# Masked cross-attention with layer norm and residual, then an int8-quantised feed-forward

A Trainium2 kernel in raw Bass, and a series of changes to it. Each change is traced through the code, then its result is given.

The kernel works through 32 tiles of 128 rows: head steps for tiles 0 to 3, a `Fori` of three trips over eight tiles each, and an unrolled tail for tiles 28 to 31. The sync, tensor, scalar, vector and Pool engines each run their own stream of steps, and counting semaphores awaited through `wait_count`, `wait_dma` and similar helpers order them. Most buffers are rings of two, four or eight slots picked by `slot`, and PSUM banks such as `ps_scores`, `ps_ut` and `ps_ffn` hold matmul and transpose results. Normalised rows, and the probabilities of the middle tiles, go out to DRAM and come back in 32-row blocks so that the vector engine can finish their transposes. The quantised integers are turned by DMA transposes, except for the last three tiles, which the tensor engine turns.

## The inputs

The reference program's inputs, by name, type and shape:

~~~text
x: float32 [8, 512, 512]
ctx_1024: float32 [8, 512, 512]
mask_BxSxS2_fk0: float32 [8, 512, 512]
L0_xattn_weights: float32 [512, 512]
L0_xattn_bias: float32 [512]
L0_ffn_weight_q: int8 [512, 512]
L0_ffn_weight_scale: float32 [512]
L0_ffn_bias: float32 [512]
~~~

## The kernel

This version passes the check below. Parts that the changes do not touch are left out, as marked.

~~~python
from contextlib import ExitStack
import concourse.bass as bass
from concourse import mybir
F32 = mybir.dt.float32
F32R = mybir.dt.float32r
BF16 = mybir.dt.bfloat16
I8 = mybir.dt.int8
I32 = mybir.dt.int32
ALU = mybir.AluOpType
ACT = mybir.ActivationFunctionType
AX_X = mybir.AxisListType.X
P = 128
D = 512
NT = D // P
BLOCK = 32
QUADS = P // BLOCK
BATCHES = 8
ROWS = 512
TILES = BATCHES * ROWS // P
PER_BATCH = ROWS // P
SCORE_DIV = 0.72
LN_EPS = 1e-5
QUANT_EPS = 1e-6
QMAX = 127.0
ROUND_MAGIC = 1.5 * 2.0 ** 23
BODY = 2 * PER_BATCH
PHASE = PER_BATCH
HEAD = -PER_BATCH
LOOP_FIRST = PER_BATCH
LOOPS = (TILES - 2 * PER_BATCH) // BODY
TAIL = LOOP_FIRST + LOOPS * BODY
TAIL_STEPS = PER_BATCH + 2
FILLS = 8
WARM_UPS = 7
BETWEEN = 3
LAST_WARM_UPS = 8
BY_PE_ROWS = 2
SUMS_FROM = PER_BATCH + 1
START_GAP = 96
BY_PE = TAIL + 1
BOUNCED_FROM = PER_BATCH - 1
POOL_LO_FROM = PER_BATCH - 1
LAST = TILES - 1
HALF = D // 2
def exists(base, n):
    return not isinstance(base, int) or 0 <= base + n < TILES
def last_batch(base):
    return isinstance(base, int) and base == TAIL
def in_loop(base):
    return not isinstance(base, int)
def steady(base, d):
    return not isinstance(base, int) or 0 < base + d < TAIL
def slot(n, ring):
    return (PHASE + n) % ring
def wait_count(eng, sem, base, n):
    if isinstance(base, int):
        if base + n > 0:
            eng.wait_ge(sem, base + n)
    else:
        assert LOOP_FIRST + n > 0
        eng.wait_ge(sem, base + n)
def wait_dma(eng, sems, base, n):
    ring = len(sems)
    uses = (PHASE + n) // ring + 1
    eng.wait_ge(sems[slot(n, ring)], base * (16 // ring) + (16 * uses - PHASE * (16 // ring)))
# ... lines 66 to 68 left out
def wait_blocks(eng, sems, base, n):
    eng.wait_ge(sems[slot(n, 2)], base * (8 * QUADS) + 8 * QUADS * (n - n % 2))
# ... lines 71 to 77 left out
def wait_bounced(eng, sems, base, n, dmas=1):
    eng.wait_ge(sems[slot(n, 2)], base * (8 * dmas) + 16 * dmas * ((n - 1) // 2))
# ... lines 80 to 83 left out
def is_middle(base, d):
    return not isinstance(base, int) or base + d == PER_BATCH - 1
# ... lines 86 to 94 left out
def xattn_ffn_kernel(nc, x, ctx_rows, mask, weights, attn_bias, weight_q, weight_scale, ffn_bias, out):
# ... lines 96 to 99 left out
    norm_rows = nc.dram_tensor("norm_rows", [TILES * P, D], F32, kind="Internal").ap()
    prob_rows = nc.dram_tensor("prob_rows", [TILES * P, ROWS], F32, kind="Internal").ap()
    with ExitStack() as stack:
        def sb(name, shape, dt=F32):
            return stack.enter_context(nc.sbuf_tensor(name, shape, dt))
        def bank(name):
            return stack.enter_context(nc.psum_tensor(name, [P, D], F32))
        def sem(name):
            return stack.enter_context(nc.semaphore(name))
        def sems(name, n):
            return [sem(f"{name}{i}") for i in range(n)]
# ... lines 111 to 189 left out
        ps_ut = bank("ps_ut")
        ps_ffn = bank("ps_ffn")
        first_ct_banks = [ps_ct, ps_vw, ps_pt, ps_attn]
        first_vw_banks = [ps_vw, ps_attn, ps_ut, ps_ffn]
        last_attn_banks = [ps_vw, ps_ct]
        last_ffn_banks = [ps_attn, ps_xt]
        last_ut_banks = [ps_ut, ps_pt]
        x_loaded = sems("x_loaded", 8)
        x_blocks_loaded = sems("x_blocks_loaded", 2)
        ctx_loaded = sems("ctx_loaded", 2)
        mask_loaded = sems("mask_loaded", 4)
        out_stored = sems("out_stored", 2)
        last_stored = sem("last_stored")
# ... lines 203 to 287 left out
        def col(tile, n):
            k = slot(n, 4)
            return tile[:, k:k + 1]
# ... lines 291 to 294 left out
        def is_tile(base, n, tile):
            return isinstance(base, int) and base + n == tile
        def ffn_bank(base, n):
            return ps_scores if is_tile(base, n, LAST - 1) else ps_ffn
        def half_of(h):
            return slice(h * HALF, (h + 1) * HALF)
        def flat(ap):
            return ap.rearrange("p t d -> p (t d)")
        def vw_bank(base, n):
            if isinstance(base, int) and base + n < PER_BATCH + 3:
                return ps_vw
            return [ps_vw, ps_ut][slot(n, 2)]
# ... lines 307 to 311 left out
        def _(sp):
            def load_x(tile, k):
                sp.dma_start(x_in[:, k, :], x_rows[bass.ds(tile, P), :]).then_inc(x_loaded[k], 16)
            def load_blocks(into, src, row, n, tiles, loaded):
                k = slot(n, 4)
                rows = src[bass.ds(row, tiles * P), :].rearrange("(a i) d -> i a d", i=BLOCK)
                for b in range(QUADS):
                    blocks = into[b * BLOCK:(b + 1) * BLOCK, k:k + tiles, :]
                    sp.dma_start(blocks.rearrange("i t (a c) -> i (t a) c", a=QUADS),
                                 rows[:, :, b * P:(b + 1) * P]).then_inc(loaded[k // 2], 16)
            def load_rows(base, n, row):
                quads = norm_rows[bass.ds(row, P), :].rearrange("(a i) d -> i a d", i=BLOCK)
                wait_rows(sp, norm_rows_stored, base, n)
                for b in range(QUADS):
                    blocks = x_blocks[b * BLOCK:(b + 1) * BLOCK, slot(n, 4), :]
                    sp.dma_start(blocks.rearrange("i (a c) -> i a c", a=QUADS),
                                 quads[:, :, b * P:(b + 1) * P]).then_inc(x_blocks_loaded[slot(n, 2)], 16)
            def load_mask(tile, k):
                sp.dma_start(mask_in[:, k, :], mask_rows[bass.ds(tile, P), :]).then_inc(mask_loaded[k], 16)
# ... lines 331 to 349 left out
            def load_ffn_constants():
                sp.dma_start(ffn_bias_wide[:, :], ffn_bias.rearrange("(a d) -> a d", a=1).to_broadcast([P, D])) \
                    .then_inc(ffn_bias_loaded, 16)
                sp.dma_start(wscale_wide[:, :], weight_scale.rearrange("(a d) -> a d", a=1).to_broadcast([P, D])) \
                    .then_inc(wscale_loaded, 16)
            def store_probs(base, n, row):
                wait_count(sp, probs_ready, base, n + 1)
                sp.dma_start(prob_rows[bass.ds(row, P), :], probs[:, slot(n, 2), :]) \
                    .then_inc(prob_rows_stored[slot(n, 2)], 16)
            def load_probs(base, n, row):
                quads = prob_rows[bass.ds(row, P), :].rearrange("(a i) d -> i a d", i=BLOCK)
                wait_bounced(sp, prob_rows_stored, base, n)
                for b in range(QUADS):
                    blocks = p_blocks[b * BLOCK:(b + 1) * BLOCK, slot(n, 2), :]
                    sp.dma_start(blocks.rearrange("i (a c) -> i a c", a=QUADS),
                                 quads[:, :, b * P:(b + 1) * P]).then_inc(p_blocks_loaded[slot(n, 2)], 16)
            def turn_integers(base, n):
                wait_count(sp, x1_int_ready, base, n + 1)
                sp.nop(nofuse=True)
                k = slot(n, 2)
                sp.dma_start_transpose(xq_t[:, k, :, :], x1_int[:, k, :]).then_inc(xq_t_turned[k], 16)
            def step(base, d, row):
                bounced = in_loop(base) or is_tile(base, d, TAIL)
                n = d + 1
                if is_tile(base, n, BY_PE_ROWS):
                    sp.wait_ge(w_lo_ready, NT)
                    sp.wait_ge(bias_terms_ready, NT)
                if exists(base, n) and not is_tile(base, n, 1):
                    load_rows(base, n, row + n * P)
                if bounced:
                    store_probs(base, d - 1, row + (d - 1) * P)
                n = d + 4
                if exists(base, n):
                    wait_count(sp, x1_ready, base, n - 8 + 1)
                    load_x(row + n * P, slot(n, 8))
                n = d + 2
                if exists(base, n):
                    wait_count(sp, probs_ready, base, n - 4 + 1)
                    load_mask(row + n * P, slot(n, 4))
                n = d + 4
                if n % 2 == 0 and exists(base, n) and not is_tile(base, n, PER_BATCH) \
                        and not is_tile(base, n, PER_BATCH + 2):
                    wait_count(sp, ct_raw_ready, base, n - 4 + 2 - PER_BATCH)
                    load_blocks(ctx_in, ctx_flat, row + n * P, n, 2, ctx_loaded)
                if is_tile(base, d, 1):
                    load_ffn_constants()
                    sp.wait_ge(wq_rows_ready, 1)
                    for o in range(NT):
                        sp.dma_start_transpose(wq_t[:, :, o * P:(o + 1) * P], wq_rows[:, o, :]) \
                            .then_inc(wq_turned, 16)
                if is_tile(base, d, PER_BATCH - 1):
                    sp.wait_ge(wq_turned, 16 * NT)
                if bounced:
                    load_probs(base, d - 1, row + (d - 1) * P)
                n = d - 3
                if exists(base, n) and (in_loop(base) or base + n < BY_PE):
                    turn_integers(base, n)
                n = d - 4
                if is_tile(base, n, LAST):
                    for h in range(2):
                        sp.wait_ge(last_out_ready, h + 1)
                        sp.dma_start(out_rows[LAST * P:TILES * P, half_of(h)], last_out[:, half_of(h)]) \
                            .then_inc(last_stored, 16)
                elif last_batch(base):
                    wait_count(sp, out_ready, base, n + 1)
                    k = slot(n, 2)
                    sp.dma_start(out_rows[bass.ds(row + n * P, P), :], out_tile[:, k, :]) \
                        .then_inc(out_stored[k], 16)
            for d in range(PER_BATCH, BODY):
                step(HEAD, d, HEAD * P)
            with sp.Fori(0, LOOPS) as pair:
                base = sp.snap(pair * BODY + LOOP_FIRST)
                row = sp.snap(pair * (BODY * P) + LOOP_FIRST * P)
                for d in range(BODY):
                    step(base, d, row)
            for d in range(TAIL_STEPS + 2):
                step(TAIL, d, TAIL * P)
            sp.wait_ge(out_stored[0], 16 * (TILES // 2 + 1))
            sp.wait_ge(out_stored[1], 16 * (TILES // 2))
            sp.wait_ge(last_stored, 2 * 16)
        @block.tensor
        def _(pe):
# ... lines 432 to 434 left out
            def transpose4(bank_, src, done, eye=identity):
                for t in range(NT):
                    last = nc.tensor.transpose(bank_[:, t * P:(t + 1) * P], src[:, t * P:(t + 1) * P], eye[:, :])
                last.then_inc(done, 1)
# ... lines 439 to 497 left out
            def step(base, d):
# ... lines 499 to 510 left out
                        wait_count(pe, ct_lo_ready, base, d + PER_BATCH)
                    wait_count(pe, probs_ready, base, d)
                    product3(ps_scores[:, :], lambda t: xt_hi[:, k, t, :], lambda t: xt_lo[:, k, t, :],
                             lambda t: ct_hi[:, half, t, :], lambda t: ct_lo[:, half, t, :], scores_done)
                def turn_integers(n):
                    if is_tile(base, n, LAST):
                        pe.wait_ge(xq_t_ready, base + n - BY_PE)
                        for h in range(2):
                            pe.wait_ge(last_x1_int_ready, h + 1)
                            for t in range(h * NT // 2, (h + 1) * NT // 2):
                                turned = nc.tensor.transpose(last_ut_banks[h][:, :].bitcast(BF16)[:, t * P:(t + 1) * P],
                                                             x1_int[:, slot(n, 2), t * P:(t + 1) * P],
                                                             identity16[:, :])
                            turned.then_inc(ut_done, 1)
                        return
                    wait_count(pe, x1_int_ready, base, n + 1)
                    if not is_tile(base, n, BY_PE):
                        pe.wait_ge(xq_t_ready, base + n - BY_PE)
                    transpose4(ps_ut[:, :].bitcast(BF16), x1_int[:, slot(n, 2), :], ut_done, identity16)
                def turn_probs(n):
                    wait_count(pe, probs_ready, base, n + 1)
                    if not is_tile(base, n, TAIL):
                        wait_count(pe, pt_lo_ready, base, n)
                    transpose4(ps_pt, probs[:, slot(n, 2), :], pt_done)
# ... lines 535 to 537 left out
                def attend_last(k1, half1):
                    pe.wait_ge(pt_hi_ready, TILES)
                    for h in range(2):
                        into = last_attn_banks[h][:, 0:HALF]
# ... lines 542 to 551 left out
                def attend(n):
# ... lines 553 to 562 left out
                    else:
                        wait_count(pe, x1_ready, base, n if not is_tile(base, n, TAIL) else n - 1)
                    if is_tile(base, n, 0):
                        pe.wait_ge(bias_w_ready, 1)
# ... lines 567 to 569 left out
                def feed_forward(n):
                    if isinstance(base, int) and base + n >= BY_PE:
                        pe.wait_ge(xq_t_ready, base + n + 1 - BY_PE)
                    else:
                        if is_tile(base, n, 0):
                            pe.wait_ge(wq_turned, 16 * NT)
                        wait_dma(pe, xq_t_turned, base, n)
                    if is_tile(base, n, LAST):
                        for h in range(2):
                            for t in range(NT):
                                if t == NT // 2:
                                    pe.wait_ge(xq_t_ready, base + n + 2 - BY_PE)
                                last = nc.tensor.matmul(last_ffn_banks[h][:, 0:HALF], xq_t[:, slot(n, 2), t, :],
                                                        wq_t[:, t, half_of(h)], start=(t == 0), stop=(t == NT - 1))
                            last.then_inc(last_ffn_done, 1)
                        return
                    if not is_tile(base, n, LAST - 1):
                        wait_count(pe, ffn_out_ready, base, n)
# ... lines 588 to 591 left out
                def next_vw(n):
                    wait_count(pe, ct_lo_ready, base, n + 1)
                    if isinstance(base, int) and base + n < PER_BATCH + 3:
                        wait_count(pe, vw_lo_ready, base, n if not is_tile(base, n, PER_BATCH) else d + 1)
                    else:
                        wait_count(pe, vw_lo_ready, base, n - 1)
# ... lines 598 to 643 left out
        def _(act):
# ... lines 645 to 648 left out
            def normalise(base, n):
                k = slot(n, 4)
                wait_count(act, norm1_ready, base, n + 1)
                if exists(base, n - 2) and not is_tile(base, n - 2, 0) and not is_tile(base, n - 2, 1):
                    wait_rows(act, norm_rows_stored, base, n - 2)
                nc.scalar.activation(x_norm[:, slot(n, 2), :], x_in[:, slot(n, 8), :], ACT.Identity,
                                     bias=norm1[:, k, 1:2], scale=norm1[:, k, 0:1]).then_inc(x_norm_ready, 1)
# ... lines 656 to 666 left out
            def store_rows(base, n, row):
                wait_count(act, x_norm_ready, base, n + 1)
                act.dma_start(norm_rows[bass.ds(row, P), :], x_norm[:, slot(n, 2), :]).then_inc(norm_rows_stored[slot(n, 2)], 16)
            def split_x(n, whole):
                nc.scalar.activation(flat(xt_hi[:, slot(n, 2), :, :]), whole, ACT.Copy).then_inc(xt_hi_ready, 1)
            def split_vw(base, n, bank_):
                wait_count(act, vw_done, base, n + 1)
                nc.scalar.activation(vw_hi[:, batch_of(n), slot(n, PER_BATCH), :], bank_[:, :],
                                     ACT.Copy).then_inc(vw_hi_ready, 1)
            act.wait_ge(ones_ready, 1)
            nc.scalar.activation(ones_r[:, :], ones[:, :], ACT.Copy).then_inc(ones_r_ready, 1)
            for t in range(PER_BATCH):
                if t == 1:
# ... lines 680 to 683 left out
                act.wait_ge(first_ct_done, t + 1)
                split_ctx(PER_BATCH + t, first_ct_banks[t][:, :].rearrange("p (t k) -> p t k", t=NT))
            for t in range(NT):
                act.wait_ge(w_loaded[t], 16)
                nc.scalar.activation(w_hi[:, t, :], w_raw[:, t, :], ACT.Copy).then_inc(w_hi_ready, 1)
            normalise(HEAD, PER_BATCH + 1)
            act.wait_ge(bias_terms_ready, NT)
            nc.scalar.activation(bias_terms_hi[:, :], bias_terms[:, :], ACT.Copy).then_inc(bias_hi_ready, 1)
            def step(base, d):
                def clear_integers(n):
                    act.wait_ge(ut_done, base + n + 1 - BY_PE)
                    wait_count(act, ffn_done, base, n - 1)
                    if is_tile(base, n, LAST):
                        for h in range(2):
                            act.wait_ge(ut_done, base + n + 1 + h - BY_PE)
                            nc.scalar.activation(flat(xq_t[:, slot(n, 2), h * NT // 2:(h + 1) * NT // 2, :]),
                                                 last_ut_banks[h][:, :].bitcast(BF16)[:, half_of(h)],
                                                 ACT.Copy).then_inc(xq_t_ready, 1)
                        return
                    nc.scalar.activation(flat(xq_t[:, slot(n, 2), :, :]), ps_ut[:, :].bitcast(BF16)[:, 0:D],
                                         ACT.Copy).then_inc(xq_t_ready, 1)
                def round_integers(n):
                    wait_count(act, neg_gain_ready, base, n + 1)
                    nc.scalar.activation(x1_round[:, slot(n, 2), :], x1_neg[:, slot(n, 2), :], ACT.Identity,
                                         bias=round_magic[:, 0:1], scale=col(neg_gain, n)).then_inc(x1_round_ready, 1)
                def store_integers(n):
                    wait_count(act, x1_round_ready, base, n + 1)
                    if last_batch(base):
                        if base + n - 2 < BY_PE:
                            wait_dma(act, xq_t_turned, base, n - 2)
                        else:
                            act.wait_ge(ut_done, base + n - 1 - BY_PE)
                    nc.scalar.activation(x1_int[:, slot(n, 2), :], x1_round[:, slot(n, 2), :], ACT.Copy,
                                         bias=-ROUND_MAGIC).then_inc(x1_int_ready, 1)
                def split_next_ctx(n):
                    wait_count(act, ct_raw_ready, base, n + 1 - PER_BATCH)
                    split_ctx(n, ct_raw[:, slot(n, 2), :, :])
# ... lines 721 to 731 left out
                def split_bounced_probs(n):
                    wait_count(act, pt_raw_ready, base, n + 1 - BOUNCED_FROM)
                    wait_count(act, attn_done, base, n - 1)
                    nc.scalar.activation(flat(pt_hi[:, slot(n, 2), :, :]), flat(pt_raw[:, :, :]),
                                         ACT.Copy).then_inc(pt_hi_ready, 1)
# ... lines 737 to 790 left out
                    exponentials()
                if is_tile(base, d, 0):
                    normalise(base, d + 2)
                    store_rows(base, d + 2, (base + d + 2) * P)
                    for t in range(2):
                        split_vw(base, d + t, first_vw_banks[t])
                    act.wait_ge(first_xt_done, 2)
                    split_x(d + 1, ps_xt[:, :])
                    split_next_ctx(d + 5)
                elif exists(base, d + 1):
                    split_next_x()
                if summed(base, d + 4):
                    add_up_x(base, d + 4)
# ... lines 804 to 819 left out
                if is_tile(base, d, 0):
                    for t in range(2, PER_BATCH):
                        split_vw(base, d + t, first_vw_banks[t])
                    act.wait_ge(bias_w_done, 1)
                    nc.scalar.activation(bias_w[:, :], ps_attn[:, :], ACT.Copy).then_inc(bias_w_ready, 1)
                if summed(base, d + 4):
                    add_up_squares(base, d + 4)
# ... lines 827 to 830 left out
                if exists(base, d + 3):
                    normalise(base, d + 3)
                if exists(base, d + 4):
                    split_vw(base, d + 4, vw_bank(base, d + 4))
                if exists(base, d + 3):
                    store_rows(base, d + 3, (base + d + 3) * P)
                if is_tile(base, d, 2):
                    round_integers(d - 2)
                    store_integers(d - 2)
            run_steps(act, step)
        @block.vector
        def _(dve):
            def lo_part(lo, whole, hi, ready):
                nc.vector.tensor_tensor(lo, whole, hi.bitcast(F32), ALU.subtract).then_inc(ready, 1)
            def split_x(base, n, whole):
                wait_count(dve, xt_hi_ready, base, n + 1)
                lo_part(flat(xt_lo[:, slot(n, 2), :, :]), whole, flat(xt_hi[:, slot(n, 2), :, :]), xt_lo_ready)
            def turn_x(base, n):
                wait_blocks(dve, x_blocks_loaded, base, n)
                wait_count(dve, xt_lo_pool_ready, base, n - 1 - POOL_LO_FROM)
                turn_blocks(xt_raw[:, slot(n, 2), :, :], x_blocks[:, slot(n, 4), :], xt_raw_ready)
            def turn_blocks(into, blocks, ready):
                nc.vector.transpose(into.rearrange("p t (a i) -> p t a i", a=QUADS),
                                    blocks.rearrange("p (a j t) -> p t a j", a=QUADS, t=NT)).then_inc(ready, 1)
            def split_first_ctx(t):
                dve.wait_ge(ct_hi_ready, t + 1)
# ... lines 857 to 859 left out
            def turn_ctx(base, n):
                wait_pair(dve, ctx_loaded, base, n)
                wait_count(dve, ct_lo_ready, base, n - 1)
                turn_blocks(ct_raw[:, slot(n, 2), :, :], ctx_in[:, slot(n, 4), :], ct_raw_ready)
            def split_vw(base, n, bank_):
                j = slot(n, PER_BATCH)
                wait_count(dve, vw_hi_ready, base, n + 1)
                lo_part(vw_lo[:, batch_of(n), j, :], bank_[:, :], vw_hi[:, batch_of(n), j, :], vw_lo_ready)
# ... lines 868 to 894 left out
            def step(base, d):
                def scale_ffn(n):
                    wait_count(dve, ffn_done, base, n + 1)
                    wait_count(dve, x_scale_ready, base, n + 1)
                    if last_batch(base):
                        wait_count(dve, out_ready, base, n - 1)
                    nc.vector.scalar_tensor_tensor(out=ffn_out[:, slot(n, 2), :], in0=ffn_bank(base, n)[:, :],
                                                   scalar=col(x_scale, n), in1=wscale_wide[:, :], op0=ALU.mult,
                                                   op1=ALU.mult).then_inc(ffn_out_ready, 1)
                def residual(n):
                    wait_count(dve, attn_done, base, n + 1)
# ... lines 906 to 908 left out
                    nc.vector.scalar_tensor_tensor(out=x1[:, slot(n, 2), :], in0=attn_bank(base, n)[:, :],
                                                   scalar=col(inv_sum, n), in1=x_in[:, slot(n, 8), :], op0=ALU.mult,
                                                   op1=ALU.add, accum_out=col(x1_sum, n)).then_inc(x1_ready, 1)
                    wait_count(dve, x1_ready, base, n + 1)
                    nc.vector.tensor_scalar(meanvar2[:, slot(n, 4), 0:1], col(x1_sum, n), 1.0 / D, None,
                                            ALU.mult).then_inc(meanvar2_ready, 1)
                def turn_probs(n):
                    wait_bounced(dve, p_blocks_loaded, base, n, QUADS)
                    turn_blocks(pt_raw[:, :, :], p_blocks[:, slot(n, 2), :], pt_raw_ready)
                def split_bounced_probs(n):
                    wait_count(dve, pt_hi_ready, base, n + 1)
                    lo_part(flat(pt_lo[:, slot(n, 2), :, :]), flat(pt_raw[:, :, :]),
                            flat(pt_hi[:, slot(n, 2), :, :]), pt_lo_ready)
                def highest():
                    wait_count(dve, scores_done, base, d + 1)
                    nc.vector.tensor_reduce(col(neg_max, d), ps_scores[:, :], AX_X, ALU.max,
                                            negate=True).then_inc(neg_max_ready, 1)
                def masked():
                    wait_count(dve, exp_ready, base, d + 1)
                    wait_dma(dve, mask_loaded, base, d)
                    into, exps, mask_tile = probs[:, slot(d, 2), :], ps_scores[:, :], mask_in[:, slot(d, 4), :]
                    if is_middle(base, d):
                        into = into.rearrange("p (c t) -> p t c", t=NT)
                        exps = exps.rearrange("p (t c) -> p t c", t=NT)
                        mask_tile = mask_tile.rearrange("p (t c) -> p t c", t=NT)
                    nc.vector.tensor_tensor(into, exps, mask_tile, ALU.mult).then_inc(probs_ready, 1)
                def invert_sum():
                    nc.vector.reciprocal(col(inv_sum, d), col(prob_sum, d)).then_inc(inv_sum_ready, 1)
                def split_probs(n):
                    wait_count(dve, pt_hi_ready, base, n + 1)
                    lo_part(flat(pt_lo[:, slot(n, 2), :, :]), ps_pt[:, :], flat(pt_hi[:, slot(n, 2), :, :]),
                            pt_lo_ready)
                def largest(n):
                    wait_count(dve, x1_neg_ready, base, n + 1)
                    nc.vector.tensor_reduce(col(abs_max, n), x1_neg[:, slot(n, 2), :], AX_X, ALU.max,
                                            apply_absolute_value=True).then_inc(abs_max_ready, 1)
                def gains(n):
                    wait_count(dve, abs_max_ready, base, n + 1)
                    wait_count(dve, rstd2_ready, base, n + 1)
                    nc.vector.tensor_scalar(col(q_range, n), col(abs_max, n), col(rstd2, n), QUANT_EPS,
                                            ALU.mult, ALU.max).then_inc(q_range_ready, 1)
                    wait_count(dve, q_range_ready, base, n + 1)
                    nc.vector.reciprocal(col(inv_range, n), col(q_range, n)).then_inc(inv_range_ready, 1)
                    nc.vector.tensor_scalar(col(x_scale, n), col(q_range, n), 1.0 / QMAX, None,
                                            ALU.mult).then_inc(x_scale_ready, 1)
                    wait_count(dve, inv_range_ready, base, n + 1)
                    nc.vector.tensor_scalar(col(neg_gain, n), col(inv_range, n), col(rstd2, n), -QMAX,
                                            ALU.mult, ALU.mult).then_inc(neg_gain_ready, 1)
# ... lines 957 to 959 left out
                def residual_last(h):
# ... lines 961 to 966 left out
                    nc.vector.scalar_tensor_tensor(out=x1[:, slot(n, 2), half_of(h)],
                                                   in0=last_attn_banks[h][:, 0:HALF], scalar=col(inv_sum, n),
                                                   in1=x_in[:, slot(n, 8), half_of(h)],
                                                   op0=ALU.mult, op1=ALU.add).then_inc(last_x1_ready, 1)
                    dve.wait_ge(last_x1_ready, h + 1)
                    nc.vector.bn_stats(last_stats2[:, h, :],
                                       x1[:, slot(n, 2), half_of(h)]).then_inc(last_stats2_ready, 1)
                def aggregate_last():
                    n = LAST - TAIL
                    dve.wait_ge(last_stats2_ready, 2)
                    nc.vector.bn_aggr(meanvar2[:, slot(n, 4), :],
                                      last_stats2.rearrange("p h s -> p (h s)")).then_inc(meanvar2_ready, 1)
                def round_last():
                    n = LAST - TAIL
                    dve.wait_ge(neg_gain_ready, TILES)
                    for h in range(2):
                        nc.vector.tensor_scalar(x1_round[:, slot(n, 2), half_of(h)], x1_neg[:, slot(n, 2), half_of(h)],
                                                col(neg_gain, n), ROUND_MAGIC, ALU.mult,
                                                ALU.add).then_inc(last_x1_round_ready, 1)
                        dve.wait_ge(last_x1_round_ready, h + 1)
                        dve.wait_ge(ut_done, TILES - 2 - BY_PE)
                        nc.vector.tensor_scalar(x1_int[:, slot(n, 2), half_of(h)], x1_round[:, slot(n, 2), half_of(h)],
                                                ROUND_MAGIC, None, ALU.subtract).then_inc(last_x1_int_ready, 1)
                def finish_last():
                    n = LAST - TAIL
                    dve.wait_ge(x1_plus_ready, TILES)
                    for h in range(2):
                        dve.wait_ge(last_ffn_done, h + 1)
                        nc.vector.tensor_tensor(last_out[:, half_of(h)], last_ffn_banks[h][:, 0:HALF],
                                                wscale_wide[:, half_of(h)], ALU.mult).then_inc(last_ffn_out_ready, 1)
                        dve.wait_ge(last_ffn_out_ready, h + 1)
                        nc.vector.scalar_tensor_tensor(out=last_out[:, half_of(h)], in0=last_out[:, half_of(h)],
                                                       scalar=col(x_scale, n), in1=last_x1_plus[:, half_of(h)],
                                                       op0=ALU.mult, op1=ALU.add).then_inc(last_out_ready, 1)
                if is_middle(base, d):
                    turn_ctx(base, d + 4)
                    if in_loop(base):
                        gains(d - 3)
                        scale_ffn(d - 4)
                    else:
                        dve.wait_ge(wscale_loaded, 16)
                    highest()
                    turn_x(base, d + 1)
                    masked()
# ... lines 1011 to 1065 left out
                    x_statistics(base, d + 3)
                if is_tile(base, d, 0):
                    x_mean_var(d + 3)
                if exists(base, d):
                    invert_sum()
                if is_tile(base, d, 0):
                    dve.wait_ge(bias_hi_ready, 1)
                    lo_part(bias_terms_lo[:, :], bias_terms[:, :], bias_terms_hi[:, :], bias_lo_ready)
                    for t in range(2):
                        split_vw(base, d + t, first_vw_banks[t])
                    turn_ctx(base, d + 5)
                    split_x(base, d + 1, ps_xt[:, :])
                elif is_tile(base, d, 1):
                    split_x(base, d + 1, flat(xt_raw[:, slot(d + 1, 2), :, :]))
                if is_tile(base, d, 1):
                    x_mean_var(d + 3)
# ... lines 1082 to 1090 left out
                elif last_batch(base) and exists(base, d - 1):
# ... lines 1092 to 1098 left out
                    nc.vector.scalar_tensor_tensor(out=x1[:, slot(n, 2), :], in0=ps_attn[:, :], scalar=col(inv_sum, n),
                                                   in1=x_in[:, slot(n, 8), :], op0=ALU.mult,
                                                   op1=ALU.add).then_inc(x1_ready, 1)
                    wait_count(dve, x1_ready, base, n + 1)
                    nc.vector.bn_stats(stats2[:, slot(n, 4), :], x1[:, slot(n, 2), :]).then_inc(stats2_ready, 1)
                    wait_count(dve, stats2_ready, base, n + 1 - TAIL)
                    nc.vector.bn_aggr(meanvar2[:, slot(n, 4), :], stats2[:, slot(n, 4), :]).then_inc(meanvar2_ready, 1)
                elif exists(base, d - 1):
                    residual(d - 1)
                if exists(base, d) and not is_tile(base, d, LAST):
                    split_probs(d)
                if is_tile(base, d, 0):
                    for t in range(2, PER_BATCH):
                        split_vw(base, d + t, first_vw_banks[t])
                    turn_ctx(base, d + 6)
                elif exists(base, d - 1) and not last_batch(base):
                    largest(d - 1)
                if is_tile(base, d, 2):
                    gains(d - 2)
                if exists(base, d + 4):
                    split_vw(base, d + 4, vw_bank(base, d + 4))
                if is_tile(base, d - 2, LAST):
                    finish_last()
            run_steps(dve, step)
        @block.gpsimd
        def _(pool):
            nc.gpsimd.memset(ones[:, :], 1.0).then_inc(ones_ready, 1)
            nc.gpsimd.memset(identity[:, :], 0.0).then_inc(fills_done, 1)
            nc.gpsimd.memset(minus_half[:, :], -0.5).then_inc(fills_done, 1)
            nc.gpsimd.memset(round_magic[:, :], ROUND_MAGIC).then_inc(fills_done, 1)
            nc.gpsimd.memset(scale1[:, 0:1], -1.0).then_inc(fills_done, 1)
            nc.gpsimd.memset(scale1[:, 1:2], SCORE_DIV ** 2).then_inc(fills_done, 1)
            nc.gpsimd.memset(eps1[:, :], LN_EPS * SCORE_DIV ** 2).then_inc(fills_done, 1)
            nc.gpsimd.memset(eps2[:, :], LN_EPS).then_inc(fills_done, 1)
            nc.gpsimd.memset(sum_scale[:, :], -1.0 / D).then_inc(fills_done, 1)
            pool.wait_ge(fills_done, FILLS)
            nc.gpsimd.affine_select(out=identity[:, :], in_=identity[:, :], compare_op=ALU.not_equal, fill=1.0,
                                    base=0, pattern=[[-1, P]], channel_multiplier=1).then_inc(identity_ready, 1)
            pool.wait_ge(identity_ready, 1)
            for k in range(2):
                nc.gpsimd.memset(stored_start[:, k:k + 1], 0.0).then_inc(out_stored[k], 16)
            nc.gpsimd.tensor_copy(identity16[:, :], identity[:, :]).then_inc(identity16_ready, 1)
            def norm_factors(base, n):
                k = slot(n, 4)
                if in_loop(base) or base + n >= SUMS_FROM:
                    if not in_loop(base):
                        wait_count(pool, x_squares_ready, base, n + 1 - SUMS_FROM)
                    nc.gpsimd.tensor_scalar(col(var_eps1, n), col(x_squares, n), SCORE_DIV ** 2 / D,
                                            LN_EPS * SCORE_DIV ** 2, ALU.mult, ALU.add).then_inc(var_eps1_ready, 1)
                else:
                    wait_count(pool, meanvar1_ready, base, n + 1)
                    nc.gpsimd.tensor_tensor(scaled1[:, k, :], meanvar1[:, k, :], scale1[:, :],
                                            ALU.mult).then_inc(scaled1_ready, 1)
                    wait_count(pool, scaled1_ready, base, n + 1)
                    nc.gpsimd.tensor_tensor(col(var_eps1, n), scaled1[:, k, 1:2], eps1[:, :],
                                            ALU.add).then_inc(var_eps1_ready, 1)
                wait_count(pool, var_eps1_ready, base, n + 1)
                wait_count(pool, x_norm_ready, base, n - 4 + 1)
                nc.gpsimd.tensor_tensor(norm1[:, k, 0:1], col(var_eps1, n), minus_half[:, :],
                                        ALU.pow).then_inc(rstd1_ready, 1)
                wait_count(pool, rstd1_ready, base, n + 1)
                nc.gpsimd.tensor_tensor(norm1[:, k, 1:2], scaled1[:, k, 0:1], norm1[:, k, 0:1],
                                        ALU.mult).then_inc(norm1_ready, 1)
# ... lines 1162 to 1167 left out
            def step(base, d):
                def add_up(n):
                    wait_count(pool, ffn_out_ready, base, n + 1)
                    wait_count(pool, x1_plus_ready, base, n + 1)
                    wait_stored(pool, out_stored, base, n - 2)
                    nc.gpsimd.tensor_tensor(out_tile[:, slot(n, 2), :], ffn_out[:, slot(n, 2), :],
                                            x1_plus[:, slot(n, 2), :], ALU.add).then_inc(out_ready, 1)
                def split_next_ctx(n):
                    j = slot(n, PER_BATCH)
                    wait_count(pool, ct_hi_ready, base, n + 1)
                    nc.gpsimd.tensor_tensor(ct_lo[:, batch_of(n), :, j * P:(j + 1) * P], ct_raw[:, slot(n, 2), :, :],
                                            ct_hi[:, batch_of(n), :, j * P:(j + 1) * P].bitcast(F32),
                                            ALU.subtract).then_inc(ct_lo_ready, 1)
# ... lines 1181 to 1192 left out
                def add_bias():
                    wait_dma(pool, x_loaded, base, d)
                    if is_tile(base, d, 0):
                        pool.wait_ge(bias_w_ready, 1)
                    wait_count(pool, x_norm_ready, base, d + 1)
                    nc.gpsimd.tensor_tensor(x_in[:, slot(d, 8), :], x_in[:, slot(d, 8), :], bias_w[:, :],
                                            ALU.add).then_inc(x_plus_ready, 1)
                def inverse_deviation(n):
                    if isinstance(base, int) and base + n >= TAIL:
                        wait_count(pool, meanvar2_ready, base, n + 1)
                    else:
                        wait_count(pool, x1_squares_ready, base, n + 1)
                    nc.gpsimd.tensor_tensor(col(var_eps2, n), meanvar2[:, slot(n, 4), 1:2], eps2[:, :],
                                            ALU.add).then_inc(var_eps2_ready, 1)
                    wait_count(pool, var_eps2_ready, base, n + 1)
                    nc.gpsimd.tensor_tensor(col(rstd2, n), col(var_eps2, n), minus_half[:, :],
                                            ALU.pow).then_inc(rstd2_ready, 1)
                def add_ffn_bias(n):
                    if is_tile(base, n, 0):
                        pool.wait_ge(ffn_bias_loaded, 16)
                    into = x1_plus[:, slot(n, 2), :]
                    if is_tile(base, n, LAST):
                        into = last_x1_plus
                        pool.wait_ge(last_x1_ready, 2)
                    else:
                        wait_count(pool, x1_ready, base, n + 1)
                        if last_batch(base):
                            wait_count(pool, out_ready, base, n - 1)
                    nc.gpsimd.tensor_tensor(into, x1[:, slot(n, 2), :], ffn_bias_wide[:, :],
                                            ALU.add).then_inc(x1_plus_ready, 1)
# ... lines 1223 to 1256 left out
                    inverse_deviation(d - 3)
                if last_batch(base) and exists(base, d + 1):
                    split_next_x()
                if exists(base, d):
                    add_bias()
                if is_tile(base, d, 1):
                    add_ffn_bias(d - 1)
                elif is_tile(base, d, 2):
                    inverse_deviation(d - 2)
                    add_ffn_bias(d - 1)
                if last_batch(base) and exists(base, d - 1):
                    add_up(d - 4)
                    add_ffn_bias(d - 2)
                    if is_tile(base, d - 1, TAIL):
                        inverse_deviation(d - 2)
# ... lines 1272 to 1278 left out
_INS = ['x', 'ctx_1024', 'mask_BxSxS2_fk0', 'L0_xattn_weights', 'L0_xattn_bias', 'L0_ffn_weight_q',
        'L0_ffn_weight_scale', 'L0_ffn_bias']
def kernel(**inputs):
# ... lines 1282 to 1287 left out
    for name in _INS:
# ... lines 1289 to 1292 left out
        args.append(nc.dram_tensor(f"in_{name}_dram", a.shape, _mybir.dt.from_np(a.dtype), kind="ExternalInput").ap())
    shape = arrays["in_x_dram"].shape
    args.append(nc.dram_tensor("out_0_dram", shape, _mybir.dt.from_np(_np.dtype("float32")),
# ... lines 1296 to 1300 left out
~~~

## The check

Each version is built for the chip and then run in the instruction-level simulator with its race detector on. The run must end, and the outputs must be finite and agree with the reference within bounds. A version can fail by a data race (a PSUM bank conflict among them), a semaphore race, a deadlock, NaN or inf, wrong values, a read of memory that it has not written, or a refusal by the build. The simulator fills memory that was never written with NaN and refuses most reads of bytes that still belong to an earlier tile.

## Change 1, to the kernel above

~~~diff
--- before.py
+++ after.py
@@ -914,7 +914,9 @@
                                             ALU.mult).then_inc(meanvar2_ready, 1)
                 def turn_probs(n):
                     wait_bounced(dve, p_blocks_loaded, base, n, QUADS)
-                    turn_blocks(pt_raw[:, :, :], p_blocks[:, slot(n, 2), :], pt_raw_ready)
+                    nc.vector.transpose(pt_raw.rearrange("p t (a i) -> p t a i", a=QUADS),
+                                        p_blocks[:, slot(n, 2), :].rearrange("p (a t j) -> p t a j", a=QUADS, t=NT)) \
+                        .then_inc(pt_raw_ready, 1)
                 def split_bounced_probs(n):
                     wait_count(dve, pt_hi_ready, base, n + 1)
                     lo_part(flat(pt_lo[:, slot(n, 2), :, :]), flat(pt_raw[:, :, :]),
@@ -928,9 +930,9 @@
                     wait_dma(dve, mask_loaded, base, d)
                     into, exps, mask_tile = probs[:, slot(d, 2), :], ps_scores[:, :], mask_in[:, slot(d, 4), :]
                     if is_middle(base, d):
-                        into = into.rearrange("p (c t) -> p t c", t=NT)
-                        exps = exps.rearrange("p (t c) -> p t c", t=NT)
-                        mask_tile = mask_tile.rearrange("p (t c) -> p t c", t=NT)
+                        into = into.rearrange("p (b t j) -> p t b j", b=QUADS, t=NT)
+                        exps = exps.rearrange("p (t b j) -> p t b j", b=QUADS, t=NT)
+                        mask_tile = mask_tile.rearrange("p (t b j) -> p t b j", b=QUADS, t=NT)
                     nc.vector.tensor_tensor(into, exps, mask_tile, ALU.mult).then_inc(probs_ready, 1)
                 def invert_sum():
                     nc.vector.reciprocal(col(inv_sum, d), col(prob_sum, d)).then_inc(inv_sum_ready, 1)
~~~

For the middle tiles, `masked()` now writes `probs` columns in `(b t j)` order instead of `(c t)`, and the vector engine's `turn_probs` reads `p_blocks` in `(a t j)` order. Two things are to be checked: whether the column order written to `probs` is undone by the reads of `p_blocks` so `pt_raw` is unchanged, and whether `is_middle` selects exactly the tiles bounced through `prob_rows`.

`masked()` splits `into` as `(b t j)` and `exps` and `mask_tile` as `(t b j)`, so score column 128t + 32b + j lands in `probs` column 128b + 32t + j. `load_probs` takes row 32a + i, columns 128b to 128b + 127, to partition 32b + i at offset 128a. Offset 128a + 32t + j of that partition therefore holds score column 128t + 32b + j. The read `(a t j)` addresses exactly that offset, and the vector transpose, which the Trainium skill's VectorE page limits to 32×32 blocks, exchanges i and j. The result is `pt_raw[32b + j, t, 32a + i]`, the place that the old `(c t)` order filled with c = 32b + j.

`is_middle` holds for every loop step, tiles 4 to 27, and for `base + d == PER_BATCH - 1`, tile 3. `bounced` holds in the loop and at `TAIL` and handles tile d - 1: bases 4, 12 and 20 give tiles 3 to 26, and step 28 gives tile 27. Both sets are 3 to 27. One transpose still raises `pt_raw_ready` and one multiply `probs_ready`.

Verdict: it passes the check.

Result: the version passed the check.

## Change 2, to the kernel above

~~~diff
--- before.py
+++ after.py
@@ -992,12 +992,12 @@
                     dve.wait_ge(x1_plus_ready, TILES)
                     for h in range(2):
                         dve.wait_ge(last_ffn_done, h + 1)
-                        nc.vector.tensor_tensor(last_out[:, half_of(h)], last_ffn_banks[h][:, 0:HALF],
-                                                wscale_wide[:, half_of(h)], ALU.mult).then_inc(last_ffn_out_ready, 1)
+                        nc.vector.scalar_tensor_tensor(out=last_out[:, half_of(h)], in0=last_ffn_banks[h][:, 0:HALF],
+                                                       scalar=col(x_scale, n), in1=wscale_wide[:, half_of(h)],
+                                                       op0=ALU.mult, op1=ALU.mult).then_inc(last_ffn_out_ready, 1)
                         dve.wait_ge(last_ffn_out_ready, h + 1)
-                        nc.vector.scalar_tensor_tensor(out=last_out[:, half_of(h)], in0=last_out[:, half_of(h)],
-                                                       scalar=col(x_scale, n), in1=last_x1_plus[:, half_of(h)],
-                                                       op0=ALU.mult, op1=ALU.add).then_inc(last_out_ready, 1)
+                        nc.vector.tensor_tensor(last_out[:, half_of(h)], last_out[:, half_of(h)],
+                                                last_x1_plus[:, half_of(h)], ALU.add).then_inc(last_out_ready, 1)
                 if is_middle(base, d):
                     turn_ctx(base, d + 4)
                     if in_loop(base):
~~~

In `finish_last`, the scaling by `x_scale` moves from the second operation to the first, so the second becomes a plain in-place add of `last_x1_plus`. Two things are to be checked: whether the last tile's `x_scale` column is complete before the first operation reads it, and whether `last_ffn_out_ready` orders each half's write of `last_out` before the add that reads it.

`gains` issues the write of `col(x_scale, n)` before that of `col(neg_gain, n)`, and the Trainium skill's PSUM page calls the VectorE queue strict FIFO. `round_last` waits for `neg_gain_ready` at `TILES`, the 32nd increment, which is the last tile's. Its writes of `x1_int` raise `last_x1_int_ready`. The transposes wait on that and raise `ut_done`, `clear_integers` answers with `xq_t_ready`, and `feed_forward` with `last_ffn_done`. `dve.wait_ge(last_ffn_done, h + 1)` thus stands behind the `x_scale` write, with the `neg_gain` operation and `round_last` executed in between, so the first operation reads a finished column.

The first operation on half h writes `last_out[:, half_of(h)]` and raises `last_ffn_out_ready` to h + 1. `dve.wait_ge(last_ffn_out_ready, h + 1)` precedes the add over the same 256 columns, so the in-place read follows its write. `last_x1_plus` is covered by `x1_plus_ready` at 32, ahead of the loop. The add now raises `last_out_ready`, which still gates the store. The product has the same three factors, and only `in0` of the first operation is in PSUM.

Verdict: it passes the check.

Result: the version passed the check.

## Change 3, on top of change 1

This one passes the check and is taken as given; a later change starts from it.

~~~diff
--- before.py
+++ after.py
@@ -368,13 +368,25 @@
                 sp.nop(nofuse=True)
                 k = slot(n, 2)
                 sp.dma_start_transpose(xq_t[:, k, :, :], x1_int[:, k, :]).then_inc(xq_t_turned[k], 16)
+            def store_out(base, n, row):
+                wait_count(sp, out_ready, base, n + 1)
+                k = slot(n, 2)
+                sp.dma_start(out_rows[bass.ds(row, P), :], out_tile[:, k, :]).then_inc(out_stored[k], 16)
             def step(base, d, row):
                 bounced = in_loop(base) or is_tile(base, d, TAIL)
+                n = d + 4
+                if n % 2 == 0 and exists(base, n) and not is_tile(base, n, PER_BATCH) \
+                        and not is_tile(base, n, PER_BATCH + 2):
+                    wait_count(sp, ct_raw_ready, base, n - 4 + 2 - PER_BATCH)
+                    load_blocks(ctx_in, ctx_flat, row + n * P, n, 2, ctx_loaded)
+                n = d - 4
+                if exists(base, n) and (in_loop(base) or base + n < BY_PE):
+                    turn_integers(base, n)
                 n = d + 1
                 if is_tile(base, n, BY_PE_ROWS):
                     sp.wait_ge(w_lo_ready, NT)
                     sp.wait_ge(bias_terms_ready, NT)
-                if exists(base, n) and not is_tile(base, n, 1):
+                if exists(base, n) and not is_tile(base, n, 1) and (not last_batch(base) or d == 0):
                     load_rows(base, n, row + n * P)
                 if bounced:
                     store_probs(base, d - 1, row + (d - 1) * P)
@@ -386,11 +398,6 @@
                 if exists(base, n):
                     wait_count(sp, probs_ready, base, n - 4 + 1)
                     load_mask(row + n * P, slot(n, 4))
-                n = d + 4
-                if n % 2 == 0 and exists(base, n) and not is_tile(base, n, PER_BATCH) \
-                        and not is_tile(base, n, PER_BATCH + 2):
-                    wait_count(sp, ct_raw_ready, base, n - 4 + 2 - PER_BATCH)
-                    load_blocks(ctx_in, ctx_flat, row + n * P, n, 2, ctx_loaded)
                 if is_tile(base, d, 1):
                     load_ffn_constants()
                     sp.wait_ge(wq_rows_ready, 1)
@@ -401,20 +408,17 @@
                     sp.wait_ge(wq_turned, 16 * NT)
                 if bounced:
                     load_probs(base, d - 1, row + (d - 1) * P)
-                n = d - 3
-                if exists(base, n) and (in_loop(base) or base + n < BY_PE):
-                    turn_integers(base, n)
-                n = d - 4
-                if is_tile(base, n, LAST):
+                n = d - 5
+                if is_tile(base, n + 1, LAST):
+                    store_out(base, n, row + n * P)
                     for h in range(2):
                         sp.wait_ge(last_out_ready, h + 1)
                         sp.dma_start(out_rows[LAST * P:TILES * P, half_of(h)], last_out[:, half_of(h)]) \
                             .then_inc(last_stored, 16)
-                elif last_batch(base):
-                    wait_count(sp, out_ready, base, n + 1)
-                    k = slot(n, 2)
-                    sp.dma_start(out_rows[bass.ds(row + n * P, P), :], out_tile[:, k, :]) \
-                        .then_inc(out_stored[k], 16)
+                elif last_batch(base) and d > 0:
+                    store_out(base, n, row + n * P)
+                if last_batch(base) and d < 2:
+                    load_rows(base, d + 2, row + (d + 2) * P)
             for d in range(PER_BATCH, BODY):
                 step(HEAD, d, HEAD * P)
             with sp.Fori(0, LOOPS) as pair:
@@ -834,9 +838,9 @@
                     split_vw(base, d + 4, vw_bank(base, d + 4))
                 if exists(base, d + 3):
                     store_rows(base, d + 3, (base + d + 3) * P)
-                if is_tile(base, d, 2):
-                    round_integers(d - 2)
-                    store_integers(d - 2)
+                if is_tile(base, d, 1):
+                    round_integers(d - 1)
+                    store_integers(d - 1)
             run_steps(act, step)
         @block.vector
         def _(dve):
@@ -1001,8 +1005,8 @@
                                                        scalar=col(x_scale, n), in1=last_x1_plus[:, half_of(h)],
                                                        op0=ALU.mult, op1=ALU.add).then_inc(last_out_ready, 1)
                 if is_middle(base, d):
-                    turn_ctx(base, d + 4)
                     if in_loop(base):
+                        turn_ctx(base, d + 4)
                         gains(d - 3)
                         scale_ffn(d - 4)
                     else:
@@ -1113,10 +1117,12 @@
                     for t in range(2, PER_BATCH):
                         split_vw(base, d + t, first_vw_banks[t])
                     turn_ctx(base, d + 6)
-                elif exists(base, d - 1) and not last_batch(base):
+                elif is_tile(base, d, 1):
                     largest(d - 1)
-                if is_tile(base, d, 2):
-                    gains(d - 2)
+                    gains(d - 1)
+                elif is_tile(base, d, 2):
+                    turn_ctx(base, d + 5)
+                    largest(d - 1)
                 if exists(base, d + 4):
                     split_vw(base, d + 4, vw_bank(base, d + 4))
                 if is_tile(base, d - 2, LAST):
@@ -1262,9 +1268,9 @@
                 if exists(base, d):
                     add_bias()
                 if is_tile(base, d, 1):
+                    inverse_deviation(d - 1)
                     add_ffn_bias(d - 1)
                 elif is_tile(base, d, 2):
-                    inverse_deviation(d - 2)
                     add_ffn_bias(d - 1)
                 if last_batch(base) and exists(base, d - 1):
                     add_up(d - 4)
~~~

## Change 4, to the kernel above

~~~diff
--- before.py
+++ after.py
@@ -193,7 +193,6 @@
         first_vw_banks = [ps_vw, ps_attn, ps_ut, ps_ffn]
         last_attn_banks = [ps_vw, ps_ct]
         last_ffn_banks = [ps_attn, ps_xt]
-        last_ut_banks = [ps_ut, ps_pt]
         x_loaded = sems("x_loaded", 8)
         x_blocks_loaded = sems("x_blocks_loaded", 2)
         ctx_loaded = sems("ctx_loaded", 2)
@@ -514,16 +513,9 @@
                              lambda t: ct_hi[:, half, t, :], lambda t: ct_lo[:, half, t, :], scores_done)
                 def turn_integers(n):
                     if is_tile(base, n, LAST):
-                        pe.wait_ge(xq_t_ready, base + n - BY_PE)
-                        for h in range(2):
-                            pe.wait_ge(last_x1_int_ready, h + 1)
-                            for t in range(h * NT // 2, (h + 1) * NT // 2):
-                                turned = nc.tensor.transpose(last_ut_banks[h][:, :].bitcast(BF16)[:, t * P:(t + 1) * P],
-                                                             x1_int[:, slot(n, 2), t * P:(t + 1) * P],
-                                                             identity16[:, :])
-                            turned.then_inc(ut_done, 1)
-                        return
-                    wait_count(pe, x1_int_ready, base, n + 1)
+                        pe.wait_ge(last_x1_int_ready, 1)
+                    else:
+                        wait_count(pe, x1_int_ready, base, n + 1)
                     if not is_tile(base, n, BY_PE):
                         pe.wait_ge(xq_t_ready, base + n - BY_PE)
                     transpose4(ps_ut[:, :].bitcast(BF16), x1_int[:, slot(n, 2), :], ut_done, identity16)
@@ -577,8 +569,6 @@
                     if is_tile(base, n, LAST):
                         for h in range(2):
                             for t in range(NT):
-                                if t == NT // 2:
-                                    pe.wait_ge(xq_t_ready, base + n + 2 - BY_PE)
                                 last = nc.tensor.matmul(last_ffn_banks[h][:, 0:HALF], xq_t[:, slot(n, 2), t, :],
                                                         wq_t[:, t, half_of(h)], start=(t == 0), stop=(t == NT - 1))
                             last.then_inc(last_ffn_done, 1)
@@ -687,19 +677,10 @@
                 act.wait_ge(w_loaded[t], 16)
                 nc.scalar.activation(w_hi[:, t, :], w_raw[:, t, :], ACT.Copy).then_inc(w_hi_ready, 1)
             normalise(HEAD, PER_BATCH + 1)
-            act.wait_ge(bias_terms_ready, NT)
-            nc.scalar.activation(bias_terms_hi[:, :], bias_terms[:, :], ACT.Copy).then_inc(bias_hi_ready, 1)
             def step(base, d):
                 def clear_integers(n):
                     act.wait_ge(ut_done, base + n + 1 - BY_PE)
                     wait_count(act, ffn_done, base, n - 1)
-                    if is_tile(base, n, LAST):
-                        for h in range(2):
-                            act.wait_ge(ut_done, base + n + 1 + h - BY_PE)
-                            nc.scalar.activation(flat(xq_t[:, slot(n, 2), h * NT // 2:(h + 1) * NT // 2, :]),
-                                                 last_ut_banks[h][:, :].bitcast(BF16)[:, half_of(h)],
-                                                 ACT.Copy).then_inc(xq_t_ready, 1)
-                        return
                     nc.scalar.activation(flat(xq_t[:, slot(n, 2), :, :]), ps_ut[:, :].bitcast(BF16)[:, 0:D],
                                          ACT.Copy).then_inc(xq_t_ready, 1)
                 def round_integers(n):
@@ -794,6 +775,8 @@
                     store_rows(base, d + 2, (base + d + 2) * P)
                     for t in range(2):
                         split_vw(base, d + t, first_vw_banks[t])
+                    act.wait_ge(bias_terms_ready, NT)
+                    nc.scalar.activation(bias_terms_hi[:, :], bias_terms[:, :], ACT.Copy).then_inc(bias_hi_ready, 1)
                     act.wait_ge(first_xt_done, 2)
                     split_x(d + 1, ps_xt[:, :])
                     split_next_ctx(d + 5)
@@ -979,14 +962,12 @@
                 def round_last():
                     n = LAST - TAIL
                     dve.wait_ge(neg_gain_ready, TILES)
-                    for h in range(2):
-                        nc.vector.tensor_scalar(x1_round[:, slot(n, 2), half_of(h)], x1_neg[:, slot(n, 2), half_of(h)],
-                                                col(neg_gain, n), ROUND_MAGIC, ALU.mult,
-                                                ALU.add).then_inc(last_x1_round_ready, 1)
-                        dve.wait_ge(last_x1_round_ready, h + 1)
-                        dve.wait_ge(ut_done, TILES - 2 - BY_PE)
-                        nc.vector.tensor_scalar(x1_int[:, slot(n, 2), half_of(h)], x1_round[:, slot(n, 2), half_of(h)],
-                                                ROUND_MAGIC, None, ALU.subtract).then_inc(last_x1_int_ready, 1)
+                    nc.vector.tensor_scalar(x1_round[:, slot(n, 2), :], x1_neg[:, slot(n, 2), :], col(neg_gain, n),
+                                            ROUND_MAGIC, ALU.mult, ALU.add).then_inc(last_x1_round_ready, 1)
+                    dve.wait_ge(last_x1_round_ready, 1)
+                    dve.wait_ge(ut_done, TILES - 2 - BY_PE)
+                    nc.vector.tensor_scalar(x1_int[:, slot(n, 2), :], x1_round[:, slot(n, 2), :], ROUND_MAGIC, None,
+                                            ALU.subtract).then_inc(last_x1_int_ready, 1)
                 def finish_last():
                     n = LAST - TAIL
                     dve.wait_ge(x1_plus_ready, TILES)
@@ -1069,10 +1050,10 @@
                 if exists(base, d):
                     invert_sum()
                 if is_tile(base, d, 0):
+                    for t in range(2):
+                        split_vw(base, d + t, first_vw_banks[t])
                     dve.wait_ge(bias_hi_ready, 1)
                     lo_part(bias_terms_lo[:, :], bias_terms[:, :], bias_terms_hi[:, :], bias_lo_ready)
-                    for t in range(2):
-                        split_vw(base, d + t, first_vw_banks[t])
                     turn_ctx(base, d + 5)
                     split_x(base, d + 1, ps_xt[:, :])
                 elif is_tile(base, d, 1):
~~~

The last tile's integers are now rounded, transposed and copied whole through `ps_ut` instead of in halves, and the `bias_terms` split moves after the first two `split_vw` calls. Two things are to be checked: whether all waits on `ut_done`, `xq_t_ready` and `last_x1_int_ready` match the reduced increments, and whether the later `bias_hi_ready` and `bias_lo_ready` leave no cycle of waits.

`round_last` now raises `last_x1_int_ready` once, and `turn_integers` for `LAST` waits for 1. Its second wait is `xq_t_ready` ≥ 31 - 29 = 2, so tile 30 has been copied out of `ps_ut` before `ps_ut` is overwritten. The transposes make `ut_done` 3, which `clear_integers` awaits as `base + n + 1 - BY_PE`. Its copy makes `xq_t_ready` 3, and `feed_forward` awaits 3; the wait for a fourth increment is deleted. `round_last` still waits for `ut_done` ≥ 1, tile 29's transposes, before it refills that `x1_int` slot.

The scalar engine now raises `bias_hi_ready` after `split_vw` of tiles 0 and 1, which need `vw_done` 1 and 2. The vector engine splits the same two tiles, on `vw_hi_ready` 1 and 2, before it waits for `bias_hi_ready`, so both queues take these in one order. Tile 1's product sits in `ps_attn`, and `bias_w` is read from `ps_attn` later in the scalar queue, so the bias product follows that tile and `vw_done` 2 does not need `bias_lo_ready`. Later scalar work in the step, `split_next_ctx(d + 5)`, needs `turn_ctx`, behind `lo_part`, whose `bias_hi_ready` is already issued. No circle forms.

Verdict: it passes the check.

Result: the version passed the check.

## Change 5, on top of change 3

~~~diff
--- before.py
+++ after.py
@@ -386,7 +386,10 @@
                 if is_tile(base, n, BY_PE_ROWS):
                     sp.wait_ge(w_lo_ready, NT)
                     sp.wait_ge(bias_terms_ready, NT)
-                if exists(base, n) and not is_tile(base, n, 1) and (not last_batch(base) or d == 0):
+                if exists(base, n) and not is_tile(base, n, 1) and not is_tile(base, n, LAST - 1):
+                    if is_tile(base, n, LAST):
+                        store_out(base, d - 6, row + (d - 6) * P)
+                        load_rows(base, n - 1, row + (n - 1) * P)
                     load_rows(base, n, row + n * P)
                 if bounced:
                     store_probs(base, d - 1, row + (d - 1) * P)
~~~

In the sync queue's `step`, the row-load condition now skips tile `LAST - 1`, and the branch for `LAST` first calls `store_out` and loads the rows of `LAST - 1`. Two things are to be checked: whether each tile's rows enter `x_blocks` exactly once, as the `x_blocks_loaded` counts assume, and whether each `out_tile` is stored exactly once, as the `out_stored` waits assume.

The trailing `if last_batch(base) and d < 2:` still loads tile 30 at d = 0 and tile 31 at d = 1. At d = 2, n = 3 is `LAST`, so the new branch loads tiles 30 and 31 again. Their rows enter `x_blocks` twice and add 64 increments per semaphore that no wait counts. This is a fault, but these loads are queued behind the new `store_out`, which is met first.

At d = 1, `elif last_batch(base) and d > 0:` calls `store_out` with n = 1 - 5 = -4, tile 24. At d = 2 the new call passes d - 6 = -4, tile 24 again. Both copy `out_tile` slot 0 to the same 128 output rows after waiting for `out_ready` ≥ 25. In between, the sync queue waits on `norm_rows_stored` and `x1_int_ready`, never on `out_stored`, which it awaits only at the end. The Trainium skill's DMA page says that a later copy in one queue may finish writing before an earlier one. The two writes to `out_rows` are unordered, a data race. The closing wait for 16 × 17 on `out_stored[0]` also counts one store per even tile, besides the 16 that the Pool engine adds at the start.

Verdict: it fails with a data race.

Result: the version failed with a data race.

~~~text
RaceCondition: Single-core race (core 0)
WRITE(out_0_dram) without proper synchronization with prior op WRITE(out_0_dram) that updates out_stored0 to 224, but this WRITE only waited on out_stored0 >= 208. Both are SDMA packets (numbered per (queue, engine) ring, over the whole run, in the order their producers registered them): prior is packets on HWDGE queue of SP (qSPDynamicHW) engines 0,1,2,3,4,5,6,7,8,9,10,11,12,13,14,15 (#403 on engine 0); current is packets on HWDGE queue of SP (qSPDynamicHW) engines 0,1,2,3,4,5,6,7,8,9,10,11,12,13,14,15 (#409 on engine 0): same ring (engine 0), but no packet from #403 up to (not including) #40 [cut]
[cut]
~~~
